# A change to a kernel

A Trainium2 kernel in Tile for eight cores. Each change is traced through the code before it is run; then its result is given, and at the end why.

## The inputs

From the reference program:

~~~python
kernel_name = 'mk_adaln_d1_jaxref_r8_f899e5'
~~~

The reference program's inputs, by name, type and shape, before any split over the cores:

~~~text
L0_attn_x: bfloat16 [8, 512, 128]
L0_attn_w_qkv: bfloat16 [384, 128]
L0_attn_w_swiglu: bfloat16 [256, 128]
L0_attn_w_out: bfloat16 [128, 128]
L0_ffn_gate_w: bfloat16 [16, 128]
L0_ffn_w1: bfloat16 [16, 128, 512]
L0_ffn_w2: bfloat16 [16, 512, 128]
L0_c: bfloat16 [8, 128]
L0_wmod: bfloat16 [128, 768]
~~~

## The kernel

This version passes the check below.

~~~python
import concourse.bass as bass
from concourse import mybir
F32 = mybir.dt.float32
F32R = mybir.dt.float32r
BF = mybir.dt.bfloat16
I32 = mybir.dt.int32
I16 = mybir.dt.int16
ACT = mybir.ActivationFunctionType
OP = mybir.AluOpType
ET = mybir.EngineType
AX = mybir.AxisListType
RMS_EPS = 1.1920929e-07
LN_EPS = 1e-5
NE = 16
NG = 8
CAP = 320.0
def input_shard_spec():
    return {
        "L0_attn_x": (("core_a", "core_b", "hbm"), None, None),
        "L0_c": (("core_a", "core_b", "hbm"), None),
    }
def kernel(tc, ins, outs):
    nc = tc.nc
    engines = {ET.PE, ET.Activation, ET.DVE, ET.Pool, ET.SP}
    with tc.tile_pool(name="s", bufs=1) as sp, tc.tile_pool(
        name="p", bufs=2, space=bass.MemoryType.PSUM
    ) as pp, tc.manual_schedule(engines=engines):
        body(tc, nc, sp, pp, ins, outs)
def body(tc, nc, sp, pp, ins, outs):
        out = outs[0]
        V, S, G, T = nc.vector, nc.scalar, nc.gpsimd, nc.tensor
        x = ins["L0_attn_x"]
        def st(shape, dt, name, bufs=1):
            return sp.tile(shape, dt, name=name, tag=name, bufs=bufs)
        def bank(tag, dt, shape):
            t = pp.tile([128, 2048 // mybir.dt.size(dt)], dt, name=tag, tag=tag)
            n = 1
            for d in shape[1:]:
                n *= d
            ap = t[:, 0:n]
            if len(shape) == 3:
                ap = ap.rearrange("p (a b) -> p a b", a=shape[1])
            return ap
        def psE(dt=F32, shape=(128, 512)):
            return bank("E", dt, shape)
        def psM(dt=F32, shape=(128, 512)):
            return bank("M", dt, shape)
        def psH():
            return pp.tile([128, 2, 512], F32, name="H", tag="H")
        xt = st([128, 4, 128], BF, "xt")
        nc.sync.dma_start(out=xt[:], in_=x[0, :, :].rearrange("(p j) d -> p j d", j=4))
        ccol = st([128, 1], BF, "ccol")
        S.dma_start(out=ccol[:], in_=ins["L0_c"][0, :].rearrange("(p o) -> p o", o=1))
        wm = st([128, 768], BF, "wm")
        S.dma_start(out=wm[:], in_=ins["L0_wmod"][:, :])
        S.preload_act_table_set("natural_log_exp_and_others")
        wq = st([128, 3, 128], BF, "wq")
        nc.sync.dma_start(out=wq[:], in_=ins["L0_attn_w_qkv"][:, :].rearrange("(a p) d -> p a d", p=128))
        gw = st([128, 128], BF, "gw")
        V.memset(gw[:], 0.0)
        ws = st([128, 2, 128], BF, "ws")
        nc.sync.dma_start(out=ws[:], in_=ins["L0_attn_w_swiglu"][:, :].rearrange("(a p) d -> p a d", p=128))
        wo = st([128, 128], BF, "wo")
        nc.sync.dma_start(out=wo[:], in_=ins["L0_attn_w_out"][:, :])
        nc.sync.dma_start(out=gw[:NE, :], in_=ins["L0_ffn_gate_w"][:, :])
        w1 = st([128, NE, 512], BF, "w1")
        w2 = st([128, NE, 4, 128], BF, "w2")
        for h in range(2):
            es = slice(h * 8, h * 8 + 8)
            nc.sync.dma_start(out=w1[:, es, :], in_=ins["L0_ffn_w1"][es, :, :].rearrange("e d f -> d e f"))
            nc.sync.dma_start(
                out=w2[:, es, :, :],
                in_=ins["L0_ffn_w2"][es, :, :].rearrange("e (p c) d -> p e c d", c=4),
            )
        onesf = st([128, 128], F32, "onesf")
        G.memset(onesf[:], 1.0)
        ident = st([128, 128], F32, "ident")
        G.affine_select(out=ident[:], in_=onesf[:], pattern=[[-1, 128]], channel_multiplier=1,
                        base=0, compare_op=OP.is_equal, fill=0.0)
        cst = st([128, 4], F32, "cst")
        V.memset(cst[:, 0:1], LN_EPS)
        V.memset(cst[:, 1:2], 1e-6)
        onesr = st([128, 2], F32R, "onesr")
        V.tensor_copy(out=onesr[:], in_=onesf[:, 0:2])
        identb = st([128, 128], BF, "identb")
        V.tensor_copy(out=identb[:], in_=ident[:])
        cf = st([128, 8], F32, "cf")
        V.tensor_scalar(out=cf[:, 0:1], in0=ccol[:], scalar1=-80.0, scalar2=None, op0=OP.max)
        S.activation(cf[:, 1:2], cf[:, 0:1], ACT.Exp, scale=-1.0)
        V.tensor_scalar(out=cf[:, 2:3], in0=cf[:, 1:2], scalar1=1.0, scalar2=None, op0=OP.add)
        V.reciprocal(out=cf[:, 3:4], in_=cf[:, 2:3])
        V.tensor_tensor(out=cf[:, 4:5], in0=ccol[:], in1=cf[:, 3:4], op=OP.mult)
        sc3 = st([128, 4], BF, "sc3")
        V.memset(sc3[:], 0.0)
        V.tensor_copy(out=sc3[:, 0:1], in_=cf[:, 4:5])
        V.tensor_tensor(out=cf[:, 5:6], in0=cf[:, 4:5], in1=sc3[:, 0:1], op=OP.subtract)
        V.tensor_copy(out=sc3[:, 1:2], in_=cf[:, 5:6])
        V.tensor_tensor(out=sc3[:, 2:3], in0=cf[:, 5:6], in1=sc3[:, 1:2], op=OP.subtract)
        bs = st([128, 4, 6], F32, "bs")
        mv = st([128, 4, 2], F32, "mv")
        for j in range(4):
            V.bn_stats(out=bs[:, j, :], in_=xt[:, j, :])
        for j in range(4):
            V.bn_aggr(out=mv[:, j, :], in_=bs[:, j, :])
        ls = st([128, 4], F32, "ls")
        S.activation(ls[:], mv[:, :, 1], ACT.Ln, bias=cst[:, 0:1])
        rstd = st([128, 4], F32, "rstd")
        S.activation(rstd[:], ls[:], ACT.Exp, scale=-0.5)
        pm = psM(shape=(128, 6, 4))
        for i in range(6):
            T.matmul(pm[:, i, :], lhsT=wm[:, i * 128:(i + 1) * 128], rhs=sc3[:], start=True, stop=True)
        pw = psE(BF, (128, 3, 128))
        for a in range(3):
            T.transpose(pw[:, a, :], wq[:, a, :], identb[:])
        mod = st([128, 6], F32, "mod")
        V.tensor_reduce(out=mod[:], in_=pm[:], axis=AX.X, op=OP.add)
        mca = st([128, 2], F32, "mca")
        V.tensor_scalar(out=mca[:], in0=mod[:, 1:5:3], scalar1=1.0, scalar2=None, op0=OP.add)
        xn = st([128, 4, 128], F32, "xn")
        ph = psH()
        hT = st([128, 512], F32R, "hT")
        for j in range(4):
            V.tensor_scalar(out=xn[:, j, :], in0=xt[:, j, :], scalar1=mv[:, j, 0:1], scalar2=rstd[:, j:j + 1],
                            op0=OP.subtract, op1=OP.mult)
            T.transpose(ph[:, j // 2, (j % 2) * 128:(j % 2) * 128 + 128], xn[:, j, :], ident[:])
        wqT = st([128, 3, 128], F32R, "wqT")
        S.activation(wqT[:], pw[:], ACT.Copy)
        hsq = st([128, 512], F32R, "hsq")
        S.activation(hT[:, 0:256], ph[:, 0, 0:256], ACT.Identity, scale=mca[:, 0:1], bias=mod[:, 0:1])
        V.tensor_scalar(out=hT[:, 256:512], in0=ph[:, 1, 0:256], scalar1=mca[:, 0:1], scalar2=mod[:, 0:1],
                        op0=OP.mult, op1=OP.add)
        for a in range(2):
            hs = slice(a * 256, a * 256 + 256)
            G.tensor_tensor(out=hsq[:, hs], in0=hT[:, hs].bitcast(F32), in1=hT[:, hs].bitcast(F32), op=OP.mult)
        pq = [psH(), psH()]
        def qkv(j, a):
            return pq[j // 2][:, j % 2, a * 128:(a + 1) * 128]
        for j in range(4):
            T.matmul(pq[j // 2][:, j % 2, 0:384], lhsT=hT[:, j * 128:(j + 1) * 128],
                     rhs=wqT[:].rearrange("p a d -> p (a d)"), start=True, stop=True)
        pmh = psM(shape=(128, 4, 2))
        for j in range(4):
            T.matmul(pmh[:, j, :], lhsT=hsq[:, j * 128:(j + 1) * 128], rhs=onesr[:], start=True, stop=True)
        ssk = st([128, 4], F32, "ssk")
        scr = st([128, 128], F32, "scr")
        for j in range(4):
            S.activation(scr[:], qkv(j, 1), ACT.Square, accum_out=ssk[:, j:j + 1])
        qs = st([128, 4, 6], F32, "qs")
        qv = st([128, 4, 2], F32, "qv")
        for j in range(4):
            V.bn_stats(out=qs[:, j, :], in_=qkv(j, 0))
        sa = st([128, 3, 4], F32, "sa")
        em = st([128, 4], F32, "em")
        V.tensor_scalar(out=sa[:, 1, :], in0=pmh[:, :, 0], scalar1=1.0 / 128, scalar2=RMS_EPS, op0=OP.mult, op1=OP.add)
        V.tensor_scalar(out=em[:], in0=sa[:, 1, :], scalar1=RMS_EPS, scalar2=None, op0=OP.mult)
        V.scalar_tensor_tensor(out=sa[:, 0, :], in0=ssk[:], scalar=1.0 / 128, in1=em[:], op0=OP.mult, op1=OP.add)
        sl = st([128, 3, 4], F32, "sl")
        scl = st([128, 3, 4], F32, "scl")
        S.activation(sl[:, 0:2, :], sa[:, 0:2, :], ACT.Ln)
        S.activation(scl[:, 0:2, :], sl[:, 0:2, :], ACT.Exp, scale=-0.5)
        for j in range(4):
            V.bn_aggr(out=qv[:, j, :], in_=qs[:, j, :])
        qm = st([128, 4], F32, "qm")
        V.tensor_tensor(out=qm[:], in0=qv[:, :, 0], in1=qv[:, :, 0], op=OP.mult)
        V.tensor_tensor(out=qm[:], in0=qm[:], in1=qv[:, :, 1], op=OP.add)
        V.tensor_tensor(out=sa[:, 2, :], in0=qm[:], in1=em[:], op=OP.add)
        w = st([128, 4, 128], F32R, "w")
        kv = st([128, 4, 128], F32R, "kv")
        eq = st([128, 4, 128], F32, "eq")
        nsq = st([128, 4], F32, "nsq")
        trs = st([128, 7, 128], F32R, "trs")
        ob = onesf[:].rearrange("p (o b) -> p o b", o=1)
        G.affine_select(out=trs[:, 0:3, :], in_=ob.broadcast_to([128, 3, 128]), pattern=[[0, 3], [1, 128]],
                        channel_multiplier=-1, base=0, compare_op=OP.is_gt, fill=0.0)
        G.affine_select(out=trs[:, 3:7, :], in_=ob.broadcast_to([128, 4, 128]), pattern=[[0, 4], [1, 128]],
                        channel_multiplier=-1, base=0, compare_op=OP.is_ge, fill=0.0)
        trsv = trs[:].rearrange("p a b -> p (a b)")
        for j in range(4):
            S.activation(w[:, j, :], qkv(j, 1), ACT.Exp, scale=scl[:, 0, j:j + 1])
            if j == 1:
                S.activation(sl[:, 2, :], sa[:, 2, :], ACT.Ln)
                S.activation(scl[:, 2, :], sl[:, 2, :], ACT.Exp, scale=-0.5)
                V.tensor_scalar(out=nsq[:], in0=scl[:, 2, :], scalar1=-1.0, scalar2=None, op0=OP.mult)
            V.scalar_tensor_tensor(out=kv[:, j, :], in0=qkv(j, 2), scalar=scl[:, 1, j:j + 1],
                                   in1=w[:, j, :].bitcast(F32), op0=OP.mult, op1=OP.mult)
        pcw = psE()
        pckv = psE()
        peq = psM()
        for j in range(4):
            S.activation(eq[:, j, :], qkv(j, 0), ACT.Exp, scale=nsq[:, j:j + 1])
        for j in range(4):
            T.matmul(pcw[:], lhsT=w[:, j, :], rhs=trsv[:, (3 - j) * 128:(3 - j) * 128 + 512], start=j == 0, stop=j == 3)
        for j in range(4):
            T.transpose(peq[:, 128 * j:128 * j + 128], eq[:, j, :], ident[:])
        for j in range(4):
            T.matmul(pckv[:], lhsT=kv[:, j, :], rhs=trsv[:, (3 - j) * 128:(3 - j) * 128 + 512], start=j == 0, stop=j == 3)
        eq1 = st([128, 512], F32, "eq1")
        den = st([128, 512], F32, "den")
        lnd = st([128, 512], F32, "lnd")
        rden = st([128, 512], F32, "rden")
        yT = st([128, 512], F32R, "yT")
        puv = psH()
        th = st([128, 512], F32, "th")
        sg = st([128, 512], F32, "sg")
        gT = st([128, 512], F32R, "gT")
        HS = [slice(0, 256), slice(256, 512)]
        V.tensor_scalar(out=eq1[:, HS[0]], in0=peq[:, HS[0]], scalar1=1.0, scalar2=None, op0=OP.add)
        S.activation(eq1[:, HS[1]], peq[:, HS[1]], ACT.Identity, bias=onesf[:, 0:1])
        for a in HS:
            V.scalar_tensor_tensor(out=den[:, a], in0=pcw[:, a], scalar=1e-6, in1=eq1[:, a], op0=OP.add, op1=OP.mult)
            S.activation(lnd[:, a], den[:, a], ACT.Ln)
            S.activation(rden[:, a], lnd[:, a], ACT.Exp, scale=-1.0)
        S.preload_act_table_set("gelu_apprx_tanh_and_others")
        pw2 = psM(BF, (128, 3, 128))
        for a in range(2):
            T.transpose(pw2[:, a, :], ws[:, a, :], identb[:])
        T.transpose(pw2[:, 2, :], gw[:], identb[:])
        wsT = st([128, 2, 128], F32R, "wsT")
        V.tensor_copy(out=wsT[:], in_=pw2[:, 0:2, :])
        for a in HS:
            V.tensor_tensor(out=yT[:, a], in0=pckv[:, a], in1=rden[:, a], op=OP.mult)
        for i, a in enumerate(HS):
            T.matmul(puv[:, i, 0:256], lhsT=wsT[:, 1, :], rhs=yT[:, a], start=True, stop=True)
            T.matmul(puv[:, i, 256:512], lhsT=wsT[:, 0, :], rhs=yT[:, a], start=True, stop=True)
            S.activation(th[:, a], puv[:, i, 0:256], ACT.Tanh, scale=0.5)
        gsg = st([128, 2], F32, "gsg")
        V.tensor_scalar(out=gsg[:], in0=mod[:, 2:6:3], scalar1=0.0, scalar2=2.0, op0=OP.is_ge, op1=OP.mult)
        gab = st([128, 2], F32, "gab")
        V.scalar_tensor_tensor(out=gab[:], in0=mod[:, 2:6:3], scalar=-1.0, in1=mod[:, 2:6:3], op0=OP.mult, op1=OP.max)
        V.tensor_scalar(out=gab[:], in0=gab[:], scalar1=0.25, scalar2=None, op0=OP.max)
        gg = st([128, 2], F32, "gg")
        V.scalar_tensor_tensor(out=gg[:], in0=gsg[:], scalar=-1.0, in1=gab[:], op0=OP.add, op1=OP.mult)
        RX = st([128, 144], F32R, "RX")
        RH = st([128, 144], F32R, "RH")
        RG = st([128, 144], F32R, "RG")
        g1 = st([128, 32], F32, "g1")
        V.tensor_scalar(out=g1[:, 0:16], in0=pw2[:, 2, 0:NE], scalar1=mca[:, 1:2], scalar2=None, op0=OP.mult)
        V.tensor_scalar(out=g1[:, 16:32], in0=pw2[:, 2, 0:NE], scalar1=mod[:, 3:4], scalar2=128.0, op0=OP.mult, op1=OP.mult)
        ones128 = st([128, 128], F32, "ones128")
        G.memset(ones128[:], 1.0 / 128)
        pg1 = psM(shape=(128, 32))
        T.matmul(pg1[:], lhsT=ones128[:], rhs=g1[:], start=True, stop=True)
        wof = st([128, 128], F32, "wof")
        V.tensor_scalar(out=wof[:], in0=wo[:], scalar1=gg[:, 0:1], scalar2=0.5, op0=OP.mult, op1=OP.mult)
        Gp = st([128, NE], F32, "Gp")
        lbias = st([128, NE], F32, "lbias")
        V.tensor_tensor(out=Gp[:], in0=g1[:, 0:16], in1=pg1[:, 0:16], op=OP.subtract)
        V.tensor_copy(out=lbias[:], in_=pg1[:, 16:32])
        pwo = psM(shape=(128, 144))
        T.transpose(pwo[:, 0:128], wof[:], ident[:])
        T.matmul(pwo[:, 128:144], lhsT=wof[:], rhs=Gp[:], start=True, stop=True)
        xTp = psM(BF, (128, 512))
        for j in range(4):
            T.transpose(xTp[:, j * 128:(j + 1) * 128], xt[:, j, :], identb[:])
        G.tensor_copy(out=RX[:, 0:128], in_=ident[:])
        G.tensor_copy(out=RX[:, 128:144], in_=Gp[:])
        V.tensor_scalar(out=RH[:, 0:128], in0=ident[:], scalar1=gg[:, 0:1], scalar2=None, op0=OP.mult)
        V.tensor_scalar(out=RH[:, 128:144], in0=Gp[:], scalar1=gg[:, 0:1], scalar2=None, op0=OP.mult)
        V.tensor_copy(out=RG[:], in_=pwo[:])
        xT = st([128, 512], F32R, "xT")
        S.activation(xT[:], xTp[:], ACT.Copy)
        S.preload_act_table_set("natural_log_exp_and_others")
        for i, a in enumerate(HS):
            V.scalar_tensor_tensor(out=sg[:, a], in0=th[:, a], scalar=1.0, in1=puv[:, i, 0:256], op0=OP.add, op1=OP.mult)
            V.tensor_tensor(out=gT[:, a], in0=puv[:, i, 256:512], in1=sg[:, a], op=OP.mult)
        px = [psE(shape=(128, 2, 144)), psE(shape=(128, 2, 144))]
        for j in range(4):
            o = px[j // 2][:, j % 2, :]
            js = slice(j * 128, (j + 1) * 128)
            T.matmul(o, lhsT=xT[:, js], rhs=RX[:], start=j % 2 == 0, stop=False, skip_group_check=True)
            T.matmul(o, lhsT=hT[:, js], rhs=RH[:], start=False, stop=False, skip_group_check=True)
        for j in range(4):
            o = px[j // 2][:, j % 2, :]
            js = slice(j * 128, (j + 1) * 128)
            T.matmul(o, lhsT=gT[:, js], rhs=RG[:], start=False, stop=True, skip_group_check=True)
        x1 = st([128, 4, 128], F32, "x1")
        bs2 = st([128, 4, 6], F32, "bs2")
        mv2 = st([128, 4, 2], F32, "mv2")
        for j in range(4):
            V.bn_stats(out=bs2[:, j, :], in_=px[j // 2][:, j % 2, 0:128])
        for j in range(4):
            V.bn_aggr(out=mv2[:, j, :], in_=bs2[:, j, :])
        for a in range(2):
            S.activation(x1[:, a * 2:a * 2 + 2, :], px[a][:, :, 0:128], ACT.Copy)
        ls2 = st([128, 4], F32, "ls2")
        S.activation(ls2[:], mv2[:, :, 1], ACT.Ln, bias=cst[:, 0:1])
        rs2 = st([128, 4], F32, "rs2")
        S.activation(rs2[:], ls2[:], ACT.Exp, scale=-0.5)
        def b3(ap2):
            return ap2.rearrange("p (j o) -> p j o", o=1).broadcast_to([128, 4, NE])
        def b2(ap2):
            return ap2.rearrange("p (o e) -> p o e", o=1).broadcast_to([128, 4, NE])
        iot_i = st([128, 512], I32, "iot_i")
        G.iota(iot_i[:], pattern=[[1, 512]], base=0, channel_multiplier=0)
        iot16 = st([128, 512], I16, "iot16")
        G.tensor_copy(out=iot16[:], in_=iot_i[:])
        iotf = st([128, NE], F32, "iotf")
        G.tensor_copy(out=iotf[:], in_=iot_i[:, 0:NE])
        iop_i = st([128, 4], I32, "iop_i")
        G.iota(iop_i[:], pattern=[[128, 4]], base=0, channel_multiplier=1)
        iop = st([128, 4], F32, "iop")
        G.tensor_copy(out=iop[:], in_=iop_i[:])
        trisb = st([128, 128], BF, "trisb")
        G.tensor_copy(out=trisb[:], in_=trs[:, 0, :].bitcast(F32))
        onesb = st([128, 128], BF, "onesb")
        G.memset(onesb[:], 1.0)
        identr = st([128, 128], F32R, "identr")
        G.tensor_copy(out=identr[:], in_=ident[:])
        ones1r = st([1, 128], F32R, "ones1r")
        G.tensor_copy(out=ones1r[:], in_=onesf[0:1, :])
        CC = [st([128, 5, 8], F32R, "C%d" % i) for i in range(3)]
        zz = st([128, 40], F32, "zz")
        G.memset(zz[:], 0.0)
        for i in range(3):
            G.tensor_copy(out=CC[i][:], in_=zz[:])
        o8 = onesf[:, 0:8]
        kw0 = dict(in_=o8, pattern=[[-2, 8]], channel_multiplier=1, base=0, compare_op=OP.is_equal, fill=0.0)
        klt = dict(in_=o8, pattern=[[2, 8]], channel_multiplier=-1, base=0, compare_op=OP.is_gt, fill=0.0)
        kw1 = dict(kw0, base=-1)
        eqb = st([128, 8], F32, "eqb")
        G.affine_select(out=eqb[:], **kw1)
        G.affine_select(out=CC[0][:, 0, :], **kw0)
        G.tensor_tensor(out=CC[0][:, 1, :], in0=CC[0][:, 0, :].bitcast(F32), in1=eqb[:], op=OP.add)
        G.affine_select(out=CC[0][:, 2, :], **klt)
        G.affine_select(out=CC[0][:, 3, :], **klt)
        G.affine_select(out=CC[1][:, 0, :], **kw0)
        G.affine_select(out=CC[1][:, 1, :], **kw0)
        G.affine_select(out=CC[1][:, 4, :], **kw0)
        G.affine_select(out=CC[2][:, 2, :], **kw0)
        ohc = st([128, 128], BF, "ohc")
        G.memset(ohc[:], 0.0)
        hp = st([128, 1 + 512 + 512], BF, "hp")
        G.memset(hp[:], 0.0)
        eo = st([128, 1024], BF, "eo")
        G.memset(eo[:], 0.0)
        egs = []
        for i in range(3):
            eg = st([128, 520], BF, "eg%d" % i)
            G.memset(eg[:], 0.0)
            egs.append(eg)
        ctab = st([1, 16], F32, "ctab")
        G.memset(ctab[:, 0:8], 1.0)
        G.memset(ctab[:, 8:16], 0.0)
        cmask = st([1, 8], F32, "cmask")
        pidv = G.partition_id()
        G.tensor_copy(out=cmask[:], in_=ctab[:, bass.ds(8 - pidv, 8)])
        lg = st([128, 4, NE], F32, "lg")
        for a in range(2):
            V.tensor_tensor(out=lg[:, 2 * a:2 * a + 2, :], in0=px[a][:, :, 128:144],
                            in1=rs2[:, 2 * a:2 * a + 2].rearrange("p (j o) -> p j o", o=1).broadcast_to([128, 2, NE]),
                            op=OP.mult)
        V.tensor_tensor(out=lg[:], in0=lg[:], in1=b2(lbias[:]), op=OP.add)
        nb = st([128, 4], F32, "nb")
        V.scalar_tensor_tensor(out=nb[:], in0=mv2[:, :, 0], scalar=-1.0, in1=rs2[:], op0=OP.mult, op1=OP.mult)
        xnb = st([128, 4, 128], BF, "xnb")
        for j in range(4):
            S.activation(xnb[:, j, :], px[j // 2][:, j % 2, 0:128], ACT.Identity, scale=rs2[:, j:j + 1], bias=nb[:, j:j + 1])
        m8 = st([128, 4, 8], F32, "m8")
        ix = st([128, 4, 8], mybir.dt.uint32, "ix")
        for j in range(4):
            V.max(out=m8[:, j, :], in_=lg[:, j, :])
        for j in range(4):
            V.max_index(out=ix[:, j, :], in_max=m8[:, j, :], in_values=lg[:, j, :])
        idf = st([128, 4], F32, "idf")
        V.tensor_copy(out=idf[:], in_=ix[:, :, 0])
        oh = st([128, 4, NE], BF, "oh")
        gt = st([128, 4, NE], BF, "gt")
        V.tensor_tensor(out=oh[:], in0=b2(iotf[:]), in1=b3(idf[:]), op=OP.is_equal)
        V.tensor_tensor(out=gt[:], in0=b2(iotf[:]), in1=b3(idf[:]), op=OP.is_gt)
        with nc.allow_low_precision(reason="integers up to 4"):
            V.tensor_reduce(out=ohc[:, 0:NE], in_=oh[:].rearrange("p j e -> p e j"), axis=AX.X, op=OP.add)
        zl = st([128, 4, NE], F32, "zl")
        V.tensor_tensor(out=zl[:], in0=lg[:], in1=b3(m8[:, :, 0]), op=OP.subtract)
        ez = st([128, 4, NE], F32, "ez")
        S.activation(ez[:], zl[:], ACT.Exp)
        S.preload_act_table_set("gelu_apprx_tanh_and_others")
        pr = psM(shape=(128, 4, NE))
        prf = pr.rearrange("p a b -> p (a b)")
        ohf = oh[:].rearrange("p a b -> p (a b)")
        T.matmul(pr, lhsT=trisb[:], rhs=b2(ohc[:, 0:NE]), start=True, stop=False, skip_group_check=True)
        for j in range(4):
            T.matmul(pr, lhsT=onesb[:], rhs=b2(gt[:, j, :]), start=False, stop=False, skip_group_check=True)
        for s in range(1, 4):
            T.matmul(prf[:, 16 * s:64], lhsT=identb[:], rhs=ohf[:, 0:64 - 16 * s], start=False, stop=s == 3,
                     skip_group_check=True)
        pc = psM(shape=(128, 64))
        T.matmul(pc[:, 0:1], lhsT=ohc[:], rhs=onesb[:, 0:1], start=True, stop=True)
        T.matmul(pc[:, 2:18], lhsT=onesb[:], rhs=ohc[:, 0:NE], start=True, stop=True)
        for j in range(4):
            T.matmul(pc[:, 18:34], lhsT=onesb[:], rhs=gt[:, j, :], start=j == 0, stop=j == 3)
        tmp = st([128, 4, NE], F32, "tmp")
        V.tensor_tensor(out=tmp[:], in0=pr, in1=oh[:], op=OP.mult)
        slot = st([128, 4], F32, "slot")
        V.tensor_reduce(out=slot[:], in_=tmp[:], axis=AX.X, op=OP.add)
        cz = st([128, 3], F32R, "cz")
        V.tensor_copy(out=cz[:, 0:1], in_=pc[:, 0:1])
        V.tensor_scalar(out=cz[:, 1:2], in0=pc[:, 0:1], scalar1=0.0, scalar2=None, op0=OP.is_equal)
        V.tensor_scalar(out=cz[:, 2:3], in0=pc[:, 0:1], scalar1=0.0, scalar2=None, op0=OP.is_gt)
        pv = psM(shape=(128, 40))
        for i in range(3):
            T.matmul(pv[0:1, :], lhsT=cz[:, i:i + 1], rhs=CC[i][:].rearrange("p a b -> p (a b)"), start=i == 0, stop=i == 2)
        phd = psE()
        M = [st([128, 512], BF, "M%d" % j) for j in range(4)]
        vals = st([1, 40], I32, "vals")
        crow = st([1, NE], F32, "crow")
        baser = st([128, NE], F32, "baser")
        for j in range(4):
            V.tensor_scalar(out=M[j][:], in0=iot16[:], scalar1=slot[:, j:j + 1], scalar2=None, op0=OP.is_equal)
            if j == 0:
                V.tensor_scalar(out=vals[:], in0=pv[0:1, :], scalar1=512.0, scalar2=None, op0=OP.min)
            T.matmul(phd, lhsT=xnb[:, j, :], rhs=M[j][:], start=j == 0, stop=j == 3)
        V.tensor_copy(out=crow[:], in_=pc[0:1, 2:18])
        V.tensor_copy(out=baser[:], in_=pc[:, 18:34])
        why = "counts are clamped to the buffer sizes"
        def regs(eng_t, a, b, lo, hi):
            _, v = nc.values_load_multi_w_load_instructions(
                vals[:, a:b], engines=[eng_t], min_val=lo, max_val=hi, skip_runtime_bounds_check_because=why)
            return v
        sv = regs(ET.DVE, 16, 24, 0, 512)
        dv = regs(ET.DVE, 24, 32, 0, 512)
        zv = regs(ET.DVE, 32, 40, 0, 1)
        nv = regs(ET.PE, 0, 16, 1, 512)
        for i in range(4):
            T.move_shape([T.shape_register(i * 4 + k) for k in range(4)], [[(1, nv[i * 4 + k])] for k in range(4)])
        av = regs(ET.Activation, 8, 16, 1, 512)
        for i in range(2):
            S.move_shape([S.shape_register(i * 4 + k) for k in range(4)],
                         [[(1, av[i * 4 + k]), (512, 2)] for k in range(4)])
            S.move_shape([S.shape_register(8 + i * 4 + k) for k in range(4)],
                         [[(1, av[i * 4 + k])] for k in range(4)])
        S.activation(hp[:, 1:257], phd[:, 0:256], ACT.Identity, scale=mca[:, 1:2], bias=mod[:, 3:4])
        V.tensor_scalar(out=hp[:, 257:513], in0=phd[:, 256:512], scalar1=mca[:, 1:2], scalar2=mod[:, 3:4],
                        op0=OP.mult, op1=OP.add)
        ev = st([1, 8, NE], F32, "ev")
        with tc.collective(replica_groups=[list(range(8))], shared_outs=[ev[:]], sems=1) as cc:
            (recv,) = cc.sems
            cc.remote_dma_broadcast_einops(ev[:], crow[:], remote_sem=recv, repeat="R p f -> S p R f")
            cc.wait_inc(recv, 16, acquire=[ev[:]])
        gm = st([1, 8, NE], F32, "gm")
        G.tensor_tensor(out=gm[:], in0=ev[:], in1=cmask[:].rearrange("p (b o) -> p b o", o=1).broadcast_to([1, 8, NE]),
                        op=OP.mult)
        gmr = st([1, 8, NE], F32R, "gmr")
        G.tensor_copy(out=gmr[:], in_=gm[:])
        hbs = []
        for g in range(NG):
            hb = st([128, 512], BF, "hb%d" % g)
            V.tensor_copy(out=hb[:], in_=hp[:, bass.ds(sv[g], 512)])
            hbs.append(hb)
        def mm1(g):
            hb = hbs[g]
            gl = st([128, 4, 512], BF, "gl", bufs=2)
            for half in range(2):
                pg = psH()
                for c in range(2):
                    fc = half * 2 + c
                    for e, r in ((2 * g + 1, 8 + g), (2 * g, g)):
                        sr = T.shape_register(r)
                        T.matmul(pg[:, c, :].shape_from_register(sr), lhsT=w1[:, e, fc::4],
                                 rhs=hb[:].shape_from_register(sr), start=True, stop=True, skip_group_check=True)
                sr = S.shape_register(g)
                S.activation(gl[:, half * 2:half * 2 + 2, :].shape_from_register(sr), pg[:].shape_from_register(sr),
                             ACT.Gelu_apprx_tanh)
            return gl
        def mm2(g, gl):
            pe = psE()
            for e, r in ((2 * g + 1, 8 + g), (2 * g, g)):
                sr = T.shape_register(r)
                for fc in range(4):
                    T.matmul(pe.shape_from_register(sr), lhsT=w2[:, e, fc, :],
                             rhs=gl[:, fc, :].shape_from_register(sr), start=fc == 0, stop=fc == 3,
                             skip_group_check=True)
            return pe
        def ev2(g, pe):
            sr = S.shape_register(8 + g)
            eg = egs[g % 3]
            S.activation(eg[:, 0:512].shape_from_register(sr), pe.shape_from_register(sr), ACT.Copy)
            V.tensor_scalar(out=eo[:, bass.ds(dv[g], 512)], in0=eg[:, bass.ds(zv[g], 512)], scalar1=gg[:, 1:2],
                            scalar2=None, op0=OP.mult)
        slr = st([128, 4, 128], F32R, "slr")
        srow = st([128, 512], I16, "srow")
        Mt = [st([128, 512], BF, "Mt%d" % c) for c in range(4)]
        sm = st([128, 4], F32, "sm")
        thr = st([128, NE], F32, "thr")
        tt = st([128, 4, NE], F32, "tt")
        tht = st([128, 4], F32, "tht")
        keep = st([128, 4], F32, "keep")
        wt = st([128, 4], F32, "wt")
        def side(g):
            if g == 0:
                G.tensor_copy(out=slr[:], in_=slot[:].rearrange("p (j o) -> p j o", o=1).broadcast_to([128, 4, 128]))
                V.tensor_reduce(out=sm[:], in_=ez[:], axis=AX.X, op=OP.add)
                V.reciprocal(out=sm[:], in_=sm[:])
            if g == 1:
                side.psr = psM()
                for j in range(4):
                    T.matmul(side.psr[:, j * 128:(j + 1) * 128], lhsT=slr[:, j, :], rhs=identr[:], start=True, stop=True)
                V.tensor_copy(out=srow[:], in_=side.psr)
            if 2 <= g < 6:
                c = g - 2
                V.tensor_scalar(out=Mt[c][:], in0=srow[:], scalar1=iop[:, c:c + 1], scalar2=None, op0=OP.is_equal)
            if g == 5:
                pth = psM(shape=(128, NE))
                for b in range(8):
                    T.matmul(pth, lhsT=ones1r[:], rhs=gmr[:, b, :], start=b == 0, stop=b == 7)
                V.scalar_tensor_tensor(out=thr[:], in0=baser[:], scalar=CAP, in1=pth, op0=OP.add, op1=OP.subtract)
                V.tensor_tensor(out=tt[:], in0=oh[:], in1=b2(thr[:]), op=OP.mult)
            if g == 6:
                V.tensor_reduce(out=tht[:], in_=tt[:], axis=AX.X, op=OP.add)
                V.tensor_tensor(out=keep[:], in0=slot[:], in1=tht[:], op=OP.is_lt)
                V.tensor_tensor(out=wt[:], in0=sm[:], in1=keep[:], op=OP.mult)
        prev = mm1(0)
        for g in range(1, NG + 1):
            nxt = mm1(g) if g < NG else None
            pe = mm2(g - 1, prev)
            side(g - 1)
            ev2(g - 1, pe)
            prev = nxt
        pt = psM(BF, (128, 4, 128))
        for c in range(4):
            T.transpose(pt[:, c, :], eo[:, c * 128:(c + 1) * 128], identb[:])
        eot = st([128, 4, 128], BF, "eot")
        S.activation(eot[:, 0:2, :], pt[:, 0:2, :], ACT.Copy)
        V.tensor_copy(out=eot[:, 2:4, :], in_=pt[:, 2:4, :])
        fin = st([128, 4, 128], BF, "fin")
        pys = [psH(), psH()]
        for j in range(4):
            py = pys[j // 2][:, j % 2, 0:128]
            for c in range(4):
                T.matmul(py, lhsT=Mt[c][:, j * 128:(j + 1) * 128], rhs=eot[:, c, :], start=c == 0, stop=c == 3)
            V.scalar_tensor_tensor(out=fin[:, j, :], in0=py, scalar=wt[:, j:j + 1], in1=x1[:, j, :],
                                   op0=OP.mult, op1=OP.add)
        allf = st([128, 8, 512], BF, "allf")
        with tc.collective(replica_groups=[list(range(8))], shared_outs=[allf[:]], sems=1) as cc:
            (recv,) = cc.sems
            cc.remote_dma_broadcast_einops(allf[:], fin[:].rearrange("p j d -> p (j d)"), remote_sem=recv,
                                           repeat="R p f -> S p R f")
            cc.wait_inc(recv, 16, acquire=[allf[:]])
        nc.sync.dma_start(out=out[:, :, :].rearrange("b (p j) d -> p b (j d)", j=4), in_=allf[:])
~~~

## The check

Each version is built for the chip and then run in the instruction-level simulator with its race detector on. The run must end, and the outputs must be finite and agree with the reference within bounds. A version can fail by a data race, a semaphore race, a deadlock, NaN or inf, wrong values, a read of memory that it has not written, or a refusal by the build. The simulator fills memory that was never written with NaN and refuses most reads of bytes that still belong to an earlier tile. Tile gives a tile its slot at its first write; tiles of one tag take their slots in the order in which the code first writes them, while other ready work may be reordered; a deadlock over slots is found when the kernel is built.

## Change 1, to the kernel above

~~~diff
--- before.py
+++ after.py
@@ -1,5 +1,7 @@
 import concourse.bass as bass
 from concourse import mybir
+from concourse.libnrt import PhysicalAddress
+from concourse.replica_groups import get_dma_mask_from_physical, logical_to_physical_core_id
 F32 = mybir.dt.float32
 F32R = mybir.dt.float32r
 BF = mybir.dt.bfloat16
@@ -530,9 +532,28 @@
             V.scalar_tensor_tensor(out=fin[:, j, :], in0=py, scalar=wt[:, j:j + 1], in1=x1[:, j, :],
                                    op0=OP.mult, op1=OP.add)
         allf = st([128, 8, 512], BF, "allf")
-        with tc.collective(replica_groups=[list(range(8))], shared_outs=[allf[:]], sems=1) as cc:
-            (recv,) = cc.sems
-            cc.remote_dma_broadcast_einops(allf[:], fin[:].rearrange("p j d -> p (j d)"), remote_sem=recv,
-                                           repeat="R p f -> S p R f")
-            cc.wait_inc(recv, 16, acquire=[allf[:]])
-        nc.sync.dma_start(out=out[:, :, :].rearrange("b (p j) d -> p b (j d)", j=4), in_=allf[:])
+        outv = out[:, :, :].rearrange("b (p j) d -> p b (j d)", j=4)
+        finv = fin[:].rearrange("p j d -> p (j d)")
+        with tc.collective(replica_groups=[list(range(8))], shared_outs=[allf[:]], sems=2) as cc:
+            for arm in tc.SwitchCoreId([ET.Pool], n=128):
+                rank = arm.logical % 8
+                to = logical_to_physical_core_id(arm.logical - rank)
+                pa = PhysicalAddress.from_phys(to)
+                mask = get_dma_mask_from_physical(int(arm) % 128, to)
+                if not rank:
+                    cc.wait_entry_barrier(synchronizes=[])
+                for h in range(2):
+                    if rank:
+                        cc.remote_dma(allf[:, rank, h * 256:h * 256 + 256], finv[:, h * 256:h * 256 + 256],
+                                      remote_sem=cc.sems[h], pid=pa.pnc, routing_id=pa.rid, dma_engine_mask=mask)
+                    else:
+                        cc.wait_inc(cc.sems[h], sum_masks(arm), acquire=[allf[:, 1:8, h * 256:h * 256 + 256]])
+        for h in range(2):
+            hs = slice(h * 256, h * 256 + 256)
+            nc.sync.dma_start(out=outv[:, 1:8, hs], in_=allf[:, 1:8, hs])
+            S.dma_start(out=outv[:, 0, hs], in_=finv[:, hs])
+def sum_masks(arm):
+    to = logical_to_physical_core_id(arm.logical)
+    return sum(
+        get_dma_mask_from_physical(logical_to_physical_core_id(arm.logical + r), to).bit_count() for r in range(1, 8)
+    )
~~~

### Trace

1. The diff by hunk.
   - Two imports: `PhysicalAddress`, and `get_dma_mask_from_physical` with `logical_to_physical_core_id`.
   - The last collective loses `remote_dma_broadcast_einops` into `allf` and its `wait_inc(recv, 16, ...)`. It gains `sems=2`, a core switch on Pool with 128 arms, `remote_dma` from ranks 1 to 7, and waits on rank 0.
   - The single output DMA becomes four: for each half h, a sync DMA of `allf[:, 1:8, hs]` and a scalar-queue DMA of `finv[:, hs]` into batch row 0.
   - A module-level function `sum_masks` is added.
   - No PSUM tag changes. `allf` keeps its shape [128, 8, 512] in BF, 8192 bytes per partition, so SBUF does not grow.

2. Names. `outv` and `finv` are assigned before the collective. `sum_masks` is defined after `body` at module level, so it exists by the time `body` is called. `outv` is p, b, (j d), that is [128, 8, 512]. `outv[:, 1:8, hs]` is [128, 7, 256] and matches `allf[:, 1:8, hs]`. `outv[:, 0, hs]` and `finv[:, hs]` are both [128, 256]. `remote_dma` moves [128, 256] into `allf[:, rank, h*256:h*256+256]`, also [128, 256]. All dtypes agree wherever BF meets BF, and the output dtype is the one the old line used. Shapes close.

3. The arms by hand.
   - Arm logical 0: `rank` = 0, `to` = physical core of logical 0. It waits for the entry barrier, then for h = 0 runs `cc.wait_inc(cc.sems[0], sum_masks(arm), acquire=[allf[:, 1:8, 0:256]])`, and for h = 1 the same on `sems[1]` with columns 256 to 511.
   - Arm logical 1: `rank` = 1, `to` = physical core of logical 0. It sends `finv[:, 0:256]` to `allf[:, 1, 0:256]` on `sems[0]`, then `finv[:, 256:512]` on `sems[1]`.
   - Arm logical 4: two sends into `allf[:, 4, ...]`.
   - Arm logical 7: two sends into `allf[:, 7, ...]`.
   
   The destination of every send is the core named by `pid=pa.pnc`, which is the group's rank 0. No arm sends to ranks 1 to 7.

4. Can the wait on rank 0 be met with the wrong count? The sender uses the mask from `int(arm) % 128` to `to`. `sum_masks` uses `logical_to_physical_core_id(arm.logical + r)` to the same core, for r = 1 to 7. If `int(arm)` is the physical id, the seven masks are the same on both sides, and the total is the sum of their bits. The old wait was 16 for eight senders, so two increments per sender; that fits one increment per engine used. The Trainium skill states that only the full count means all data landed, and that DMAs in flight on one semaphore can fill each other's counts at an intermediate value. Here the value waited for is the whole sum for one half, and each half has its own semaphore. A full sum can be reached only when all seven transfers of that half are complete. No cross-fill remains.

5. Can a sender write `allf` on rank 0 before rank 0 is ready? The old code left the entry barrier to the collective. Rank 0 now has no send, and calls `cc.wait_entry_barrier(synchronizes=[])` itself. Whether `remote_dma` places the barrier wait on the sender is not in the printed lines, and no fault can be drawn from that. `allf` has a tag of its own with one buffer, so no earlier reader of the same tile is in the way.

6. The first added neighbour on Pool: `finv` is read by `remote_dma` after the last `V.scalar_tensor_tensor(out=fin[:, j, :], ...)`. That dependency crosses DVE to Pool, and the tile dependency on `fin` carries it. Nothing writes `fin` later, so the four reads by the sends and the output DMAs only share it.

7. Now the output DMAs. They stand after the switch and outside every `if rank`, so all eight cores run them. On rank 0, `allf[:, 1:8, 0:256]` and `allf[:, 1:8, 256:512]` were received and acquired; row 0 comes from its own `fin`. All eight rows are right there, and the two halves cover columns 0 to 511 without overlap. Row 0 of `allf` is neither written nor read, which is harmless.

8. Who writes `allf[:, 1:8, hs]` on rank 1 before `nc.sync.dma_start(out=outv[:, 1:8, hs], in_=allf[:, 1:8, hs])`? A search for writers of `allf`: the removed broadcast was the only one that reached every core. The new `remote_dma` names `allf[:, rank, ...]`, but its bytes land on rank 0's core. There is no memset and no local copy. On rank 1 all seven rows, 7 × 256 × 2 = 3584 bytes per partition per half, have no writer. Rank 4 and rank 7 are the same. `shared_outs=[allf[:]]` declares the region to the dependency tracking, but it moves no data. So the sync DMA on seven of the eight cores reads bytes that no instruction put there; the simulator holds NaN in them.

9. The consequence on those cores. The read copies NaN into `out[1:8]`. Beside it `S.dma_start(out=outv[:, 0, hs], in_=finv[:, hs])` places rank r's own result in row 0, which belongs to rank 0's batch shard. Every row of a non-zero rank's output is then bad. Before the change all eight cores wrote the same full result. Whether the check looks at the outputs of ranks 1 to 7 is not printed; the stated rule fails a read of unwritten memory in itself.

10. Remaining places. The two output queues write disjoint DRAM rows, so nothing races. Splitting into halves leaves 128 partitions outermost, which is legal for both queues. The first collective with `ev` is untouched. No instruction gains a PSUM operand.

11. Weighing. Rank 0 looks sound in shapes, counts and order. The fault is on ranks 1 to 7: the unconditional output DMA reads `allf[:, 1:8, hs]`, which those cores never receive. This is met on every schedule, at the sync DMA, before the NaN appears in an output and before the wrong row 0 could be compared. The forecast is a read of never-written memory, with NaN in an output as the next reading of the same fault. The doubt is that only rank 0's output may count, in which case the version would pass.

Verdict before the run: it reads memory that it has not written, or goes out of bounds (chance of passing: 35 in 100).

### Result

The version read memory that it had not written, or went out of bounds.

~~~text
concourse.bass_interp.WorkerFailure: Worker process crashed during simulation: 2 (exit code 1), 4 (exit code 1), 7 (exit code 1), 8 (exit code 1)
Worker 2 raised RuntimeError: Attempt to read data for sbuf tensor allf_935 (id: 147) accessed memory that's uninitialized
(The other workers' errors are in this exception's `raised`, and on stderr.)
~~~

## Why change 1 failed

Another version passed the same check. Against the failing version (the hunks that bear on the fault; 3 others are left out):

~~~diff
--- before.py
+++ after.py
@@ -86,6 +86,70 @@
         V.tensor_copy(out=onesr[:], in_=onesf[:, 0:2])
         identb = st([128, 128], BF, "identb")
         V.tensor_copy(out=identb[:], in_=ident[:])
+        trs = st([128, 7, 128], F32R, "trs")
+        ob = onesf[:].rearrange("p (o b) -> p o b", o=1)
+        G.affine_select(out=trs[:, 0:3, :], in_=ob.broadcast_to([128, 3, 128]), pattern=[[0, 3], [1, 128]],
+                        channel_multiplier=-1, base=0, compare_op=OP.is_gt, fill=0.0)
+        G.affine_select(out=trs[:, 3:7, :], in_=ob.broadcast_to([128, 4, 128]), pattern=[[0, 4], [1, 128]],
+                        channel_multiplier=-1, base=0, compare_op=OP.is_ge, fill=0.0)
+        iot_i = st([128, 512], I32, "iot_i")
+        G.iota(iot_i[:], pattern=[[1, 512]], base=0, channel_multiplier=0)
+        iot16 = st([128, 512], I16, "iot16")
+        G.tensor_copy(out=iot16[:], in_=iot_i[:])
+        iotf = st([128, NE], F32, "iotf")
+        G.tensor_copy(out=iotf[:], in_=iot_i[:, 0:NE])
+        iop_i = st([128, 4], I32, "iop_i")
+        G.iota(iop_i[:], pattern=[[128, 4]], base=0, channel_multiplier=1)
+        iop = st([128, 4], F32, "iop")
+        G.tensor_copy(out=iop[:], in_=iop_i[:])
+        trisb = st([128, 128], BF, "trisb")
+        G.tensor_copy(out=trisb[:], in_=trs[:, 0, :].bitcast(F32))
+        onesb = st([128, 128], BF, "onesb")
+        G.memset(onesb[:], 1.0)
+        identr = st([128, 128], F32R, "identr")
+        G.tensor_copy(out=identr[:], in_=ident[:])
+        ones1r = st([1, 128], F32R, "ones1r")
+        G.tensor_copy(out=ones1r[:], in_=onesf[0:1, :])
+        CC = [st([128, 5, 8], F32R, "C%d" % i) for i in range(3)]
+        zz = st([128, 40], F32, "zz")
+        G.memset(zz[:], 0.0)
+        for i in range(3):
+            G.tensor_copy(out=CC[i][:], in_=zz[:])
+        o8 = onesf[:, 0:8]
+        kw0 = dict(in_=o8, pattern=[[-2, 8]], channel_multiplier=1, base=0, compare_op=OP.is_equal, fill=0.0)
+        klt = dict(in_=o8, pattern=[[2, 8]], channel_multiplier=-1, base=0, compare_op=OP.is_gt, fill=0.0)
+        kw1 = dict(kw0, base=-1)
+        eqb = st([128, 8], F32, "eqb")
+        G.affine_select(out=eqb[:], **kw1)
+        G.affine_select(out=CC[0][:, 0, :], **kw0)
+        G.tensor_tensor(out=CC[0][:, 1, :], in0=CC[0][:, 0, :].bitcast(F32), in1=eqb[:], op=OP.add)
+        G.affine_select(out=CC[0][:, 2, :], **klt)
+        G.affine_select(out=CC[0][:, 3, :], **klt)
+        G.affine_select(out=CC[1][:, 0, :], **kw0)
+        G.affine_select(out=CC[1][:, 1, :], **kw0)
+        G.affine_select(out=CC[1][:, 4, :], **kw0)
+        G.affine_select(out=CC[2][:, 2, :], **kw0)
+        ohc = st([128, 128], BF, "ohc")
+        G.memset(ohc[:], 0.0)
+        hp = st([128, 1026], BF, "hp")
+        G.memset(hp[:].bitcast(F32), 0.0)
+        eo = st([128, 1024], BF, "eo")
+        G.memset(eo[:].bitcast(F32), 0.0)
+        egs = []
+        for i in range(3):
+            eg = st([128, 520], BF, "eg%d" % i)
+            G.memset(eg[:].bitcast(F32), 0.0)
+            egs.append(eg)
+        ctab = st([1, 16], F32, "ctab")
+        G.memset(ctab[:, 0:8], 1.0)
+        G.memset(ctab[:, 8:16], 0.0)
+        cmask = st([1, 8], F32, "cmask")
+        pidv = G.partition_id()
+        G.tensor_copy(out=cmask[:], in_=ctab[:, bass.ds(8 - pidv, 8)])
+        ones128 = st([128, 128], F32, "ones128")
+        G.memset(ones128[:], 1.0 / 128)
+        allf = st([128, 8, 512], BF, "allf")
+        G.memset(allf[:].bitcast(F32), 0.0)
         cf = st([128, 8], F32, "cf")
         V.tensor_scalar(out=cf[:, 0:1], in0=ccol[:], scalar1=-80.0, scalar2=None, op0=OP.max)
         S.activation(cf[:, 1:2], cf[:, 0:1], ACT.Exp, scale=-1.0)
@@ -531,7 +533,6 @@
                 T.matmul(py, lhsT=Mt[c][:, j * 128:(j + 1) * 128], rhs=eot[:, c, :], start=c == 0, stop=c == 3)
             V.scalar_tensor_tensor(out=fin[:, j, :], in0=py, scalar=wt[:, j:j + 1], in1=x1[:, j, :],
                                    op0=OP.mult, op1=OP.add)
-        allf = st([128, 8, 512], BF, "allf")
         outv = out[:, :, :].rearrange("b (p j) d -> p b (j d)", j=4)
         finv = fin[:].rearrange("p j d -> p (j d)")
         with tc.collective(replica_groups=[list(range(8))], shared_outs=[allf[:]], sems=2) as cc:
~~~

The message names `allf_935` as uninitialized. After the change each `cc.remote_dma(allf[:, rank, ...` goes to the core `to`, the group's logical rank 0, and only under `if rank:`. The only write that filled `allf` on all eight cores, `remote_dma_broadcast_einops`, is gone.

The output loop stands after the switch, so ranks 1 to 7 also run `nc.sync.dma_start(out=outv[:, 1:8, hs], in_=allf[:, 1:8, hs])`. There, 7 × 256 × 2 = 3584 bytes per partition per half have no writer. The `cc.wait_inc` only declares a count for later accesses and supplies no data. This sync DMA is the only instruction that reads `allf`, and on rank 0 it waits for the announced counts, so the refused read is this one on a nonzero rank; the message prints the tensor and the failed workers, not the instruction.

The deciding rule, that a read of unwritten bytes fails, comes from the check's description and the message. In the passing kernel the broadcast wrote all rows on every core.

The repair creates `allf` early and adds `G.memset(allf[:].bitcast(F32), 0.0)`, removing the later allocation. This silences the check rather than delivering data: ranks 1 to 7 then store zeros in rows 1 to 7. Since that version passes, those outputs evidently do not decide the check. A chip would store leftover bytes in the same places without harming rank 0's output, so likely only the checker objects (not run).

The trace in hindsight. Step 8 decided it, and its count of 3584 bytes holds.

Step 9 is false in "The read copies NaN into `out[1:8]`": the simulator refused the read. Step 3 is false in saying the arm "runs" `cc.wait_inc`: by default it executes nothing, and later accesses of the acquired bytes wait.

Step 4 rested on a guess that `int(arm)` is the physical id, and step 5 on unseen handling of the entry barrier. The repair's pass speaks for both in the simulator only.

The doubt in step 11 is settled: the unwritten read fails on its own. The second fault of step 9, wrong rows on ranks 1 to 7, remains in the passing version as zeros and each rank's own row 0.

To carry over. When a broadcast to all cores becomes sends to one core, check every later read of the receive buffer that all cores still execute, and find a local writer for it on each core that receives nothing.
